# A change to a kernel

A Trainium2 kernel in raw Bass. Each change is traced through the code before it is run; then its result is given, and at the end why.

## The inputs

From the reference program:

~~~python
kernel_name = 'mk_xattn_ffn_d1_seqx_r4_8e2e26'
~~~

The reference program's inputs, by name, type and shape:

~~~text
x: float32 [4, 512, 256]
ctx_768: float32 [4, 512, 192]
L0_xattn_Wq: float32 [256, 256]
L0_xattn_bq: float32 [256]
L0_xattn_Wk: float32 [192, 256]
L0_xattn_bk: float32 [256]
L0_xattn_Wv: float32 [192, 256]
L0_xattn_bv: float32 [256]
L0_ffn_Wr: float32 [8, 256]
L0_ffn_W1: float32 [8, 1024, 256]
L0_ffn_b1: float32 [8, 1024]
L0_ffn_W2: float32 [8, 256, 1024]
L0_ffn_b2: float32 [8, 256]
~~~

## The kernel

This version passes the check below. Parts that the changes do not touch are left out, as marked.

~~~python
import math
from contextlib import ExitStack
import concourse.bass as bass
from concourse import mybir
F32 = mybir.dt.float32
F16 = mybir.dt.float16
BF16 = mybir.dt.bfloat16
I32 = mybir.dt.int32
ALU = mybir.AluOpType
ACT = mybir.ActivationFunctionType
AX = mybir.AxisListType
P = 128
B, LQ, D = 4, 512, 256
LK, TXT = 512, 192
E, M = 8, 1024
EPS = 1e-5
LEAST = -3e38
SCALE = float(D) ** -0.5
QT = LQ // P
KT = LK // P
NT = B * QT
DC = D // P
MC = M // P
TXT2 = TXT - P
FEAT = TXT + 1
PART = [P, FEAT - P]
N = NT * P
META = 4
ROW = D + META
TR = 2 * P
REGION = TR + N
UNITS = 2 * E
RING = 4
STAGE = list(range(RING + 1)) + [(u - RING - 1) % RING for u in range(RING + 1, UNITS)]
XBUF = 3
WARM2 = 5
MQ = MC // 4
EARLY = -(-(2 * (B - 1) * LQ - E * (TR - 1)) // TR)
BLOCKS = (2 * N - EARLY * TR + E * (P - 1)) // P
SINGLES = E - 1
PAIRS = (BLOCKS - SINGLES) // 2
LATE = PAIRS + SINGLES
SLOTS = EARLY + LATE
SEG = 2 * E
XB = 2
MB = 4
WARM = 14
def expert_tiles():
    pairs = list(range(EARLY + PAIRS))
    singles = list(range(EARLY + PAIRS, SLOTS))
    alone = EARLY + PAIRS - SINGLES - 1
    return pairs[:alone] + [s for both in zip(pairs[alone:-1], singles) for s in both] + pairs[-1:]
TILES = expert_tiles()
NTILES = len(TILES)
def is_pair(t):
    return TILES[t] < EARLY + PAIRS
def halves(t):
    return 2 if is_pair(t) else 1
def width(t):
    return P * halves(t)
def chunks(t):
    return MQ * 2 // halves(t)
def groups(t):
    return MC // chunks(t)
BEFORE = [sum(halves(k) for k in range(t)) for t in range(NTILES + 1)]
GROUPS = [sum(groups(k) for k in range(t)) for t in range(NTILES + 1)]
def projection_order():
    def steps(name, b, count):
        return [(name, b, k) for k in range(count)]
    values = steps("v", 0, KT)
    order = steps("a", 0, DC) + steps("qb", 0, 1) + values[0:1] + steps("xt", 0, DC)
    order += values[1:3] + steps("q", 0, DC) + values[3:4]
    for b in range(B):
        order += steps("sum", 2 * b, 1)
        if b:
            order += steps("x2t", b - 1, DC)
        if b:
            order += steps("logits", b - 1, 1)
        if b + 1 < B:
            order += steps("xt", b + 1, DC) + steps("q", b + 1, DC)
        if b:
            order += steps("rank", b - 1, 1)
        order += steps("sum", 2 * b + 1, 1)
        if b + 1 < B:
            order += steps("v", b + 1, KT)
    order += steps("x2t", B - 1, DC) + steps("logits", B - 1, 1) + steps("rank", B - 1, 1)
    return {use: n for n, use in enumerate(order)}
def taken_by_vector(use):
    return use[0] in ("rank", "sum", "qb") or use[0:2] == ("v", 0)
def build(nc, x, ctxT, WqT, bq, WkT, WvB, WrT, W1T, b1, W2T, b2, rows, out):
    uses = projection_order()
    with ExitStack() as ctx:
        def psum(name, shape, dt=F32):
            return ctx.enter_context(nc.psum_tensor(name, shape, dt))
        def sem(name):
            return ctx.enter_context(nc.semaphore(name))
        def sb(name, shape, dt=F32, scope=ctx):
            return scope.enter_context(nc.sbuf_tensor(name, shape, dt))
        w1h = sb("w1h", [P, E, DC * M], F16)
        w1l = sb("w1l", [P, E, DC * M], F16)
        w2h = sb("w2h", [P, E, MC * D], F16)
        w2l = sb("w2l", [P, E, MC * D], F16)
        ident = sb("ident", [P, P])
        before = sb("before", [P, P], BF16)
        ones = sb("ones", [P, P], BF16)
        busy = sb("busy", [P, LQ], BF16)
        ones32 = sb("ones32", [P, P])
        half = sb("half", [P, NT])
        euler = sb("euler", [P, QT])
        rank8 = sb("rank8", [P, QT, E])
        token = sb("token", [P, NT], I32)
        lane = sb("lane", [P, 2])
        spare = sb("spare", [P, 2], I32)
        b1_sb = sb("b1_sb", [P, E, MC])
        slot_no = sb("slot_no", [P, EARLY])
        slot_row = sb("slot_row", [P, EARLY])
        slot_min = sb("slot_min", [P, LATE])
        slot_add = sb("slot_add", [P, LATE])
        slot_wide = sb("slot_wide", [P, LATE])
        expert_no = sb("expert_no", [P, E])
        seg_no = sb("seg_no", [P, SEG])
        none = sb("none", [P, SEG])
        sq = sb("sq", [P, UNITS, 2])
        total = sb("total", [P, UNITS, 2])
        bound = sb("bound", [P, UNITS, 2])
        power = sb("power", [P, UNITS, 2], I32)
        up = sb("up", [P, UNITS, 2], I32)
        down = sb("down", [P, UNITS, 2], I32)
        undo = sb("undo", [P, E])
        warm = sb("warm", [P, 2])
        base = sb("base", [P, E])
        nextrow = sb("nextrow", [P, B + 1, E])
        expert_of = sb("expert_of", [P, SLOTS], I32)
        row_of = sb("row_of", [P, SLOTS], I32)
        rank_of = sb("rank_of", [P, SLOTS])
        again = sb("again", [P, SLOTS])
        have, whole, units, pairs = (sb(name, [P, E], I32) for name in ("have", "whole", "units", "pairs"))
        whole_f, last_whole, first_whole, left, took, rest, start_row, odd = (
            sb(name, [P, E]) for name in
            ("whole_f", "last_whole", "first_whole", "left", "took", "rest", "start_row", "odd"))
        lens, last_seg, first_seg, seg_row, seg_end = (
            sb(name, [P, SEG]) for name in ("lens", "last_seg", "first_seg", "seg_row", "seg_end"))
        pair_sum = sb("pair_sum", [P, 1])
        early_hot, early_row = (sb(name, [P, EARLY, E]) for name in ("early_hot", "early_row"))
        early_expert, early_at = (sb(name, [P, EARLY]) for name in ("early_expert", "early_at"))
        late_pos, late_seg, late_at, late_stop, late_offset, late_start, late_back, late_expert = (
            sb(name, [P, LATE]) for name in
            ("late_pos", "late_seg", "late_at", "late_stop", "late_offset", "late_start", "late_back", "late_expert"))
        wr_sb = sb("wr_sb", [P, DC, E])
        x_own = sb("x_own", [P, QT, D])
        xn2 = sb("xn2", [P, QT, D])
        normT = sb("normT", [P, DC, LQ])
        send = [sb(f"send{k}", [P, QT, ROW]) for k in range(2)]
        stats = sb("stats", [P, 2, NT, 6])
        mv = sb("mv", [P, 2, NT, 2])
        vare = sb("vare", [P, 2, NT])
        rstd = sb("rstd", [P, 2, NT])
        lg = sb("lg", [P, QT, E])
        less_top, first_at, first_one, others, second_at, second_one, next_at = (
            sb(name, [P, QT, E]) for name in
            ("less_top", "first_at", "first_one", "others", "second_at", "second_one", "next_at"))
        place_of = sb("place_of", [P, 2, QT, E])
        top, gap, ratio, first8, second8, exp_sum, exp_inv = (
            sb(name, [P, QT]) for name in ("top", "gap", "ratio", "first8", "second8", "exp_sum", "exp_inv"))
        place_sum = sb("place_sum", [P, 2, QT])
        chosen = sb("chosen", [P, QT, E], BF16)
        place = sb("place", [P, B, 2, QT], I32)
        xm = sb("xm", [P, MB, 2, META])
        gates = sb("gates", [P, 4, 2])
        attn = ExitStack()
        def sa(name, shape, dt=F32):
            return sb(name, shape, dt, attn)
        staged = sa("staged", [P, RING, DC * M])
        qT = sa("qT", [P, DC, LQ])
        v_sb = sa("v_sb", [P, KT, D])
        probs = sa("probs", [P, 2, LK])
        probsT = sa("probsT", [P, 2, KT, P])
        bq_sb = sa("bq_sb", [P, DC])
        qb_sb = sa("qb_sb", [P, 2])
# ... lines 180 to 194 left out
        def sm(name, shape, dt=F32):
            return sb(name, shape, dt, moe)
# ... lines 197 to 207 left out
        t_ps = [psum(f"t_ps{i}", [P, 512]) for i in range(2)]
        o_ps = [psum(f"o_ps{i}", [P, 512]) for i in range(2)]
        h_ps = [s_ps[0], s_ps[1], t_ps[0], t_ps[1]]
        y_ps = o_ps
        wqk_in = sem("wqk_in")
        wv_in = sem("wv_in")
# ... lines 214 to 224 left out
        proj_full = sem("proj_full")
# ... lines 226 to 240 left out
        o_full = sem("o_full")
# ... lines 242 to 270 left out
        def bank_of(*use):
            return proj[uses[use] % 2]
        def unit_tiles(u):
            e = u // 2
            return (w1h[:, e, :], w1l[:, e, :]) if u % 2 == 0 else (w2h[:, e, :], w2l[:, e, :])
        def rows_in(t):
            return 16 * (t // XB + 1)
        def metas_in(t):
            return 16 * (t // MB + 1)
        def split_of(t, m):
            return GROUPS[t] + m // chunks(t) + 1
# ... lines 282 to 284 left out
            def load_unit(u):
                earlier = [k for k in range(u) if STAGE[k] == STAGE[u]]
                if earlier:
                    sp.wait_ge(low_ready, earlier[-1] + 1)
                src = W1T[u // 2] if u % 2 == 0 else W2T[u // 2]
                c = DC if u % 2 == 0 else MC
                sp.dma_start(stages[STAGE[u]].rearrange("p (c n) -> p c n", c=c),
                             src.rearrange("(c p) n -> p c n", p=P)).then_inc(staged_in[STAGE[u]], 16)
            def load_ctx(b):
                if b >= 2:
                    sp.wait_ge(s_full, QT * (b - 1))
                sp.dma_start(ctx_sb[b % 2][:, 0, :], ctxT[b, 0:P, :]).then_inc(ctx_in[b % 2], 16)
                sp.dma_start(ctx_sb[b % 2][0:TXT2, 1, :], ctxT[b, P:TXT, :]).then_inc(ctx_in[b % 2], 16)
            def load_x(b):
                if b >= XBUF:
                    sp.wait_ge(xn2_ready, b - XBUF + 1)
                    sp.wait_ge(stored, 16 * (b - XBUF + 1))
                sp.dma_start(x_sb[b % XBUF], x[b].rearrange("(t p) d -> p t d", p=P)).then_inc(x_in[b % XBUF], 16)
# ... lines 303 to 326 left out
            def load_rows(t):
                if t >= XB:
                    sp.wait_ge(h_full, GROUPS[t - XB + 1])
                if t >= MB:
                    sp.wait_ge(added, 16 * BEFORE[t - MB + 1])
                slot, wide = TILES[t], width(t)
                first = sp.value_load(row_of[0:1, slot:slot + 1], min_val=0, max_val=E * REGION - wide)
                sp.dma_start_transpose(xT[:, t % XB, :, 0:wide],
                                       rows[bass.ds(first, wide), 0:D].bitcast(F16)).then_inc(xt_in[t % XB], 16)
                sp.dma_start(xm[:, t % MB, 0:halves(t), :],
                             rows[bass.ds(first, wide), D:ROW].rearrange("(h p) d -> p h d", p=P)).then_inc(meta_in[t % MB], 16)
# ... lines 338 to 356 left out
        def _(pool):
            nc.gpsimd.memset(busy[:], 1.0).then_inc(busy_set, 1)
            nc.gpsimd.memset(ident[:], 0.0).then_inc(prep, 1)
            nc.gpsimd.memset(ones[:], 1.0).then_inc(prep, 1)
# ... lines 361 to 370 left out
            nc.gpsimd.memset(slot_wide[:, PAIRS:LATE], float(P))
            exact = dict(allow_small_or_imprecise_dtypes=True)
            nc.gpsimd.iota(spare[:], pattern=[[P, 2]], base=N, channel_multiplier=1).then_inc(prep, 1)
            pool.wait_ge(prep, 4)
# ... lines 375 to 391 left out
            def rsqrt(which, b, var, done):
                pool.wait_ge(var, b + 1)
                nc.gpsimd.tensor_tensor(rstd[:, which, b * QT:(b + 1) * QT], vare[:, which, b * QT:(b + 1) * QT],
                                        half[:, b * QT:(b + 1) * QT], ALU.pow).then_inc(done, 1)
            def split_rows(b):
                pool.wait_ge(xn2_ready, b + 1)
                if b >= 2:
                    pool.wait_ge(sent[b % 2], 32 * QT * (b // 2))
                if b == 0:
                    pool.wait_ge(pads_set, 16 * E)
                    pool.wait_ge(spare_set, 16)
                high, low = (send[b % 2][:, :, k * (D // 2):(k + 1) * (D // 2)].bitcast(F16) for k in range(2))
                nc.gpsimd.tensor_copy(high, xn2[:]).then_inc(row_split, 1)
                pool.wait_ge(row_split, 2 * b + 1)
                nc.gpsimd.tensor_tensor(low, xn2[:], high, ALU.subtract).then_inc(row_split, 1)
            def second_over_first(b):
                pool.wait_ge(gap_ready, b + 1)
                nc.gpsimd.tensor_tensor(ratio[:], euler[:], gap[:], ALU.pow).then_inc(ratio_ready, 1)
            def send_rows(b, k, tiles=range(QT)):
                pool.wait_ge(gate_ready, b + 1)
                pool.wait_ge(row_split, 2 * (b + 1))
                for q in tiles:
                    pool.indirect_dma_start(out=rows, out_offset=bass.IndirectOffsetOnAxis(ap=place[:, b, k, q:q + 1], axis=0),
                                            in_=send[b % 2][:, q, :], in_offset=None).then_inc(sent[b % 2], 16)
            rsqrt(0, 0, ln_var, ln_rstd)
            for b in range(B):
                last = b == B - 1
                if b:
                    split_rows(b - 1)
                if not last:
                    rsqrt(0, b + 1, ln_var, ln_rstd)
                if not b:
                    pool.wait_ge(prep, 5)
                    for e in range(E):
# ... lines 426 to 429 left out
                if b:
                    second_over_first(b - 1)
                    send_rows(b - 1, 0)
                if not last:
                    rsqrt(1, b, ln2_var, ln2_rstd)
                if b:
                    send_rows(b - 1, 1)
            rsqrt(1, B - 1, ln2_var, ln2_rstd)
            split_rows(B - 1)
            def scatter(t):
                for r in range(halves(t)):
                    pool.wait_ge(y_ready, BEFORE[t] + r + 1)
                    if r == 0:
                        pool.wait_ge(added, 16 * (BEFORE[t] + r))
                    pool.indirect_dma_start(out=out, out_offset=bass.IndirectOffsetOnAxis(
                                                ap=xm[:, t % MB, r, META - 1:META].bitcast(I32), axis=0),
                                            in_=y2[:, t % 2, r, :], in_offset=None, compute_op=ALU.add).then_inc(added, 16)
            second_over_first(B - 1)
            pool.wait_ge(stored, 16 * (B - 1))
            pool.wait_ge(spare_set, 16)
            scatter(0)
            send_rows(B - 1, 0)
            send_rows(B - 1, 1)
            for t in range(1, EARLY):
                scatter(t)
            pool.wait_ge(stored, 16 * B)
            for t in range(EARLY, NTILES):
                scatter(t)
        @block.tensor
        def _(pe):
            pe.wait_ge(busy_set, 1)
            for k in range(WARM):
                nc.tensor.matmul(o_ps[0][:], busy[:, 0:P], busy[:], start=True, stop=True)
            def begin(use):
                n = uses[use]
                if n >= 2:
                    pe.wait_ge(proj_free[n % 2], n // 2)
                return proj[n % 2]
            def taken(use):
                pe.wait_ge(proj_free[uses[use] % 2], uses[use] // 2 + 1)
            def fold():
                pe.wait_ge(wqk_in, 32)
                for c in range(DC):
                    bank = begin(("a", 0, c))
                    for k in range(DC):
                        i = nc.tensor.matmul(bank[:, 0:FEAT], wqT_sb[:, k, c * P:(c + 1) * P], wkT_sb[:, k, 0:FEAT],
                                             start=(k == 0), stop=(k == DC - 1))
                    i.then_inc(proj_full, 1)
                pe.wait_ge(b_in, 32)
                bank = begin(("qb", 0, 0))
                for c in range(2):
                    for k in range(DC):
                        i = nc.tensor.matmul(bank[0:PART[c], c:c + 1], wkT_sb[:, k, c * P:c * P + PART[c]], bq_sb[:, k:k + 1],
                                             start=(k == 0), stop=(k == DC - 1))
                i.then_inc(proj_full, 1)
            def values(b, chunks=range(KT)):
                pe.wait_ge(ctx_in[b % 2], 32 * (b // 2 + 1))
                for k in chunks:
                    bank = begin(("v", b, k))
                    for t in range(2):
                        i = nc.tensor.matmul(bank[:, 0:D], ctx_sb[b % 2][0:PART[t], t, k * P:(k + 1) * P],
                                             wv_sb[0:PART[t], t, :], start=(t == 0), stop=(t == 1))
                    i.then_inc(proj_full, 1)
            def turn_rows(name, b, src):
                for c in range(DC):
                    bank = begin((name, b, c))
                    for q in range(QT):
                        i = nc.tensor.transpose(bank[:, q * P:(q + 1) * P], src[:, q, c * P:(c + 1) * P], ident[:])
                    i.then_inc(proj_full, 1)
            def turn_x(b):
                pe.wait_ge(xn_ready, b + 1)
                turn_rows("xt", b, xn)
            def queries(b):
                taken(("xt", b, 0))
                taken(("xt", b, 1))
                for c in range(2):
                    bank = begin(("q", b, c))
                    for t in range(DC):
                        i = nc.tensor.matmul(bank[0:PART[c], 0:LQ], a_sb[:, t, c * P:c * P + PART[c]], normT[:, t, :],
                                             start=(t == 0), stop=(t == DC - 1))
                    i.then_inc(proj_full, 1)
            def scores(b, q):
                n = QT * b + q
                if q == 0:
                    taken(("q", b, 0))
                    taken(("q", b, 1))
                if n >= 2:
                    pe.wait_ge(p_ready, n - 1)
                for c in range(DC):
                    i = nc.tensor.matmul(s_ps[n % 2][:, 0:LK], qT[0:PART[c], c, q * P:(q + 1) * P], ctx_sb[b % 2][0:PART[c], c, :],
                                         start=(c == 0), stop=(c == DC - 1))
                i.then_inc(s_full, 1)
            def turn_probs(b, q):
                n = QT * b + q
                pe.wait_ge(p_ready, n + 1)
                if n >= 2:
                    pe.wait_ge(pt_ready, n - 1)
                for k in range(KT):
                    i = nc.tensor.transpose(t_ps[n % 2][:, k * P:(k + 1) * P], probs[:, n % 2, k * P:(k + 1) * P], ident[:])
                i.then_inc(t_full, 1)
            def attend(b, q):
                n = QT * b + q
                pe.wait_ge(pt_ready, n + 1)
                if n >= 2:
                    pe.wait_ge(x2_ready, n - 1)
                for k in range(KT):
                    i = nc.tensor.matmul(o_ps[n % 2][:, 0:D], probsT[:, n % 2, k, :], v_sb[:, k, :],
                                         start=(k == 0), stop=(k == KT - 1))
                i.then_inc(o_full, 1)
            def turn_normal(b):
                pe.wait_ge(xn2_ready, b + 1)
                turn_rows("x2t", b, xn2)
            def logits(b):
                pe.wait_ge(wr_in, 16)
                bank = begin(("logits", b, 0))
                taken(("x2t", b, 0))
                taken(("x2t", b, 1))
                for q in range(QT):
                    for c in range(DC):
                        i = nc.tensor.matmul(bank[:, q * E:(q + 1) * E], normT[:, c, q * P:(q + 1) * P],
                                             wr_sb[:, c, :], start=(c == 0), stop=(c == DC - 1))
                i.then_inc(proj_full, 1)
            def ranks(b):
                bank = begin(("rank", b, 0))
                pe.wait_ge(chosen_ready, b + 1)
                m = chosen[:].rearrange("p q e -> p (q e)")
                n = QT * E
                nc.tensor.matmul(bank[:, 0:n], before[:], m, start=True, stop=False, skip_group_check=True)
                for k in range(1, QT):
                    nc.tensor.matmul(bank[:, k * E:n], ones[:], m[:, 0:n - k * E], start=False, stop=False,
                                     skip_group_check=True)
                for k in range(QT):
                    i = nc.tensor.matmul(bank[:, n:n + E], ones[:], m[:, k * E:(k + 1) * E], start=False,
                                         stop=(k == QT - 1), skip_group_check=True)
                i.then_inc(proj_full, 1)
            def add_all(e):
                pe.wait_ge(squared, 2 * (e + 1))
                bank = begin(("sum", e, 0))
                nc.tensor.matmul(bank[:, 0:4], ones32[:], sq[:, 2 * e:2 * e + 2, :].rearrange("p u c -> p (u c)"),
                                 start=True, stop=True).then_inc(proj_full, 1)
            def keep_warm(n):
                for k in range(n):
                    nc.tensor.matmul(o_ps[0][:], busy[:, 0:P], busy[:], start=True, stop=True)
            fold()
            pe.wait_ge(wv_in, 32)
            pe.wait_ge(ones_row, 2)
            values(0, range(0, 1))
            pe.wait_ge(consts, 1)
            keep_warm(WARM2)
            turn_x(0)
            values(0, range(1, 3))
            pe.wait_ge(qb_ready, 1)
            queries(0)
            values(0, range(3, KT))
            pe.wait_ge(b1q_ready, 1)
            for b in range(B):
                last = b == B - 1
                scores(b, 0)
                if not b:
                    add_all(0)
                scores(b, 1)
                if b:
                    add_all(2 * b)
                    turn_normal(b - 1)
                turn_probs(b, 0)
                scores(b, 2)
                if b:
                    logits(b - 1)
                turn_probs(b, 1)
                attend(b, 0)
                scores(b, 3)
                if not last:
                    turn_x(b + 1)
                turn_probs(b, 2)
                attend(b, 1)
                if last:
                    ranks(b - 1)
                    add_all(2 * b + 1)
                else:
                    queries(b + 1)
                turn_probs(b, 3)
                if b and not last:
                    ranks(b - 1)
                attend(b, 2)
                if not last:
                    add_all(2 * b + 1)
                attend(b, 3)
                if not last:
                    values(b + 1)
            def hidden(t, e, piece):
                m, part = piece // 2, piece % 2
                if piece == 0:
                    pe.wait_ge(xt_in[t % XB], rows_in(t))
                group = GROUPS[t] + m // chunks(t)
                if m % chunks(t) == 0 and part == 0 and group >= 4:
                    pe.wait_ge(g_ready, group - 3)
                to = (m % chunks(t)) * width(t)
                for k in range(part * 3, part * 3 + 3):
                    w, x_at = ((w1h, 0), (w1h, DC), (w1l, 0))[k // DC]
                    c = k % DC
                    at = c * M + m * P
                    i = nc.tensor.matmul(h_ps[group % 4][:, to:to + width(t)],
                                         w[:, bass.ds(e, 1), at:at + P].rearrange("p a n -> p (a n)"),
                                         xT[:, t % XB, x_at + c, 0:width(t)],
                                         start=(k == 0), stop=(k == 3 * DC - 1))
                if m % chunks(t) == chunks(t) - 1 and part == 1:
                    i.then_inc(h_full, 1)
            def second(t, e, r, m):
                n = BEFORE[t] + r
                if m == 0 and n >= 2:
                    pe.wait_ge(y_biased, n - 1)
                if r == 0 and m % chunks(t) == 0:
                    pe.wait_ge(gs_ready, split_of(t, m))
                parts = ((gh, w2h), (gh, w2l), (gl, w2h))
                for k, (l, w) in enumerate(parts):
                    i = nc.tensor.matmul(y_ps[n % 2][:, 0:D], l[:, t % 2, m, r * P:(r + 1) * P],
                                         w[:, bass.ds(e, 1), m * D:(m + 1) * D].rearrange("p a n -> p (a n)"),
                                         start=(m == 0 and k == 0), stop=(m == MC - 1 and k == 2))
                if m == MC - 1:
                    i.then_inc(y_full, 1)
            def expert(t):
                slot = TILES[t]
                return pe.value_load(expert_of[0:1, slot:slot + 1], min_val=0, max_val=E - 1)
            pe.wait_ge(tables_ready, 1)
            now = expert(0)
            pe.wait_ge(low_ready, UNITS)
            for piece in range(2 * MC):
                hidden(0, now, piece)
            turn_normal(B - 1)
            logits(B - 1)
            for t in range(NTILES):
                then = None
                if t + 1 < NTILES:
                    if t + 1 == EARLY:
                        pe.wait_ge(tables_ready, 2)
                    then = expert(t + 1)
                    for piece in range(2 * MC):
                        hidden(t + 1, then, piece)
                for r in range(halves(t)):
                    for m in range(MC):
                        second(t, now, r, m)
                    if t == 0 and r == 0:
                        ranks(B - 1)
                now = then
        @block.scalar
        def _(act):
            act.dma_start(bq_sb[:], bq).then_inc(b_in, 16)
            act.dma_start(b1_sb[:], b1).then_inc(b_in, 16)
            def take(use, out_ap, in_ap, bias=None, scale=1.0):
                n = uses[use]
                if taken_by_vector(use):
                    return
                act.wait_ge(proj_full, n + 1)
                if bias is None:
                    nc.scalar.activation(out_ap, in_ap, ACT.Copy, scale=scale).then_inc(proj_free[n % 2], 1)
                else:
                    nc.scalar.activation(out_ap, in_ap, ACT.Identity, bias=bias, scale=scale).then_inc(proj_free[n % 2], 1)
            def soft(b, q):
                n = QT * b + q
                act.wait_ge(max_ready, n + 1)
                if n >= 2:
                    act.wait_ge(t_full, n - 1)
                nc.scalar.activation(probs[:, n % 2, :], s_ps[n % 2][:, 0:LK], ACT.Exp, bias=negmax[:, n:n + 1],
                                     accum_out=rowsum[:, n:n + 1]).then_inc(p_ready, 1)
            def take_turned(b, q):
                n = QT * b + q
                act.wait_ge(t_full, n + 1)
                if n >= 2:
                    act.wait_ge(o_full, n - 1)
                nc.scalar.activation(probsT[:, n % 2, :, :].rearrange("p a b -> p (a b)"), t_ps[n % 2][:],
                                     ACT.Copy).then_inc(pt_ready, 1)
            def square(u):
                act.wait_ge(staged_in[STAGE[u]], 16 * STAGE[0:u + 1].count(STAGE[u]))
                nc.scalar.activation(unit_tiles(u)[u < UNITS - 1].bitcast(BF16), stages[STAGE[u]], ACT.Square,
                                     accum_out=sq[:, u, 0:1]).then_inc(squared, 1)
            def high(u):
                act.wait_ge(scale_ready, u // 2 + 1)
                nc.scalar.activation(unit_tiles(u)[0], stages[STAGE[u]], ACT.Copy,
                                     scale=up[:, u, 0:1].bitcast(F32)).then_inc(high_ready, 1)
            def folded():
                for c in range(DC):
                    take(("a", 0, c), a_sb[:, c, 0:FEAT], bank_of("a", 0, c)[:, 0:FEAT])
            def values(b):
                for k in range(KT):
                    take(("v", b, k), v_sb[:, k, :], bank_of("v", b, k)[:, 0:D])
            def queries(b):
                for c in range(2):
                    take(("q", b, c), qT[0:PART[c], c, :], bank_of("q", b, c)[0:PART[c], 0:LQ],
                         bias=qb_sb[0:PART[c], c:c + 1], scale=SCALE)
            def turned_rows(name, b):
                for c in range(DC):
                    take((name, b, c), normT[:, c, :], bank_of(name, b, c)[:])
            def store(b):
                act.wait_ge(x2_ready, QT * (b + 1))
                if b:
                    act.wait_ge(stored, 16 * b)
                act.dma_start(out[b * LQ:(b + 1) * LQ, :].rearrange("(t p) d -> p t d", p=P),
                              x_sb[b % XBUF]).then_inc(stored, 16)
            def take_logits(b):
                take(("logits", b, 0), lg[:].rearrange("p a b -> p (a b)"), bank_of("logits", b, 0)[:, 0:QT * E])
# ... lines 730 to 736 left out
            for b in range(B):
                u = QT * b
                last = b == B - 1
                soft(b, 0)
                if not b:
                    high(0)
                soft(b, 1)
# ... lines 744 to 760 left out
                else:
                    square(u + 2)
                if b and not last:
                    high(u + 1)
                soft(b, 3)
                if not last:
                    turned_rows("xt", b + 1)
                take_turned(b, 2)
                if not last:
                    square(u + 3)
                    queries(b + 1)
# ... lines 772 to 779 left out
                high(u + 2)
                if not last:
                    values(b + 1)
                high(u + 3)
                store(b)
                if not last:
                    square(u + 5)
            nc.scalar.activation(warm[:, 1:2], warm[:, 0:1], ACT.Gelu).then_inc(warmed, 1)
# ... lines 788 to 811 left out
        def _(dve):
            links = [0]
            def link(ins):
                links[0] += 1
                ins.then_inc(chain, 1)
                dve.wait_ge(chain, links[0])
            def set_out():
                dve.wait_ge(b_in, 32)
                dve.wait_ge(consts, 1)
                link(nc.vector.tensor_tensor(b1q[:], b1_sb[:], b1_sb[:], ALU.mult))
                link(nc.vector.tensor_scalar(b1q[:], b1q[:], 4.0, None, ALU.mult))
                nc.vector.tensor_reduce(sq[:].rearrange("p (e k) c -> p e k c", k=2)[:, :, 0, 1], b1q[:], AX.X,
                                        ALU.add).then_inc(b1q_ready, 1)
                link(nc.vector.tensor_copy(nextrow[:, 0, :], base[:]))
            def query_bias():
                n = uses["qb", 0, 0]
                dve.wait_ge(proj_full, n + 1)
                nc.vector.tensor_scalar(qb_sb[:, 0:1], proj[n % 2][:, 0:1], SCALE, None, ALU.mult).then_inc(qb_ready, 1)
                nc.vector.tensor_scalar(qb_sb[0:PART[1], 1:2], proj[n % 2][0:PART[1], 1:2], SCALE, None,
                                        ALU.mult).then_inc(proj_free[n % 2], 1)
            def first_values(chunks):
                for k in chunks:
                    n = uses["v", 0, k]
                    dve.wait_ge(proj_full, n + 1)
                    nc.vector.tensor_copy(v_sb[:, k, :], proj[n % 2][:, 0:D]).then_inc(proj_free[n % 2], 1)
            def aggregate(which, b, ready, done):
                dve.wait_ge(ready, QT * (b + 1))
                for q in range(QT):
                    i = nc.vector.bn_aggr(mv[:, which, QT * b + q, :], stats[:, which, QT * b + q, :])
                link(i)
                tiles = slice(QT * b, QT * (b + 1))
                nc.vector.tensor_scalar(vare[:, which, tiles], mv[:, which, tiles, 1], EPS, None, ALU.add).then_inc(done, 1)
            def normal(which, b, q, dst, src):
                n = QT * b + q
                return nc.vector.tensor_scalar(dst, src, mv[:, which, n, 0:1], rstd[:, which, n:n + 1],
                                               ALU.subtract, ALU.mult)
            def ln1_moments(b):
                dve.wait_ge(x_in[b % XBUF], 16 * (b // XBUF + 1))
                for q in range(QT):
                    nc.vector.bn_stats(stats[:, 0, QT * b + q, :], x_sb[b % XBUF][:, q, :]).then_inc(stats1_ready, 1)
                aggregate(0, b, stats1_ready, ln_var)
            def ln1_apply(b):
                dve.wait_ge(ln_rstd, b + 1)
                if b:
                    dve.wait_ge(proj_full, uses["xt", b - 1, 1] + 1)
                for q in range(QT):
                    i = normal(0, b, q, xn[:, q, :], x_sb[b % XBUF][:, q, :])
                i.then_inc(xn_ready, 1)
            def ln2_apply(b):
                dve.wait_ge(ln2_rstd, b + 1)
                if b:
                    dve.wait_ge(proj_full, uses["x2t", b - 1, 1] + 1)
                    dve.wait_ge(row_split, 2 * b)
                for q in range(QT):
                    i = normal(1, b, q, xn2[:, q, :], x_sb[b % XBUF][:, q, :])
                i.then_inc(xn2_ready, 1)
            def row_max(b, q):
                n = QT * b + q
                dve.wait_ge(s_full, n + 1)
                nc.vector.tensor_reduce(negmax[:, n:n + 1], s_ps[n % 2][:, 0:LK], AX.X, ALU.max,
                                        negate=True).then_inc(max_ready, 1)
            def invert(b, q):
                n = QT * b + q
                dve.wait_ge(p_ready, n + 1)
                nc.vector.reciprocal(rowinv[:, n:n + 1], rowsum[:, n:n + 1]).then_inc(inv_ready, 1)
            def residual(b, q):
                n = QT * b + q
                dve.wait_ge(inv_ready, n + 1)
                dve.wait_ge(o_full, n + 1)
                nc.vector.scalar_tensor_tensor(out=x_sb[b % XBUF][:, q, :], in0=o_ps[n % 2][:, 0:D], scalar=rowinv[:, n:n + 1],
                                               in1=x_sb[b % XBUF][:, q, :], op0=ALU.mult, op1=ALU.add).then_inc(x2_ready, 1)
                dve.wait_ge(x2_ready, n + 1)
                nc.vector.bn_stats(stats[:, 1, n, :], x_sb[b % XBUF][:, q, :]).then_inc(stats2_ready, 1)
            def scale(e):
                n = uses["sum", e, 0]
                both = slice(2 * e, 2 * e + 2)
                sums = proj[n % 2][:, 0:4].rearrange("p (u c) -> p u c", c=2)
                dve.wait_ge(proj_full, n + 1)
                nc.vector.tensor_copy(total[:, both, :], sums).then_inc(proj_free[n % 2], 1)
                dve.wait_ge(proj_free[n % 2], n // 2 + 1)
                nc.vector.tensor_scalar(bound[:, both, 0], total[:, both, 0], 2.0, 2.0 ** -100, ALU.mult, ALU.max)
                link(nc.vector.scalar_tensor_tensor(out=bound[:, both, 1], in0=total[:, both, 0], scalar=4.0 * D,
                                                    in1=total[:, both, 1], op0=ALU.mult, op1=ALU.add))
                link(nc.vector.tensor_scalar(power[:, both, :], bound[:, both, :].bitcast(I32), 24, None, ALU.logical_shift_right))
                nc.vector.tensor_scalar(up[:, both, :], power[:, both, :], -2.0 ** 23, 205 * 2.0 ** 23, ALU.mult,
                                        ALU.add).then_inc(scale_ready, 1)
                link(nc.vector.tensor_scalar(down[:, both, :], power[:, both, :], 2.0 ** 23, 49 * 2.0 ** 23, ALU.mult, ALU.add))
            def low(u, parts=(0, 1)):
                dve.wait_ge(high_ready, u + 1)
                hi, lo = unit_tiles(u)
                for k in parts:
                    n = slice(k * M, (k + 1) * M)
                    i = nc.vector.scalar_tensor_tensor(out=lo[:, n], in0=stages[STAGE[u]][:, n], scalar=up[:, u, 0:1].bitcast(F32),
                                                       in1=hi[:, n], op0=ALU.mult, op1=ALU.subtract)
                if 1 in parts:
                    i.then_inc(low_ready, 1)
            def wide(a):
                return a.unsqueeze(2).to_broadcast([P, QT, E])
            def route_logits(b):
                n = uses["logits", b, 0]
                dve.wait_ge(proj_free[n % 2], n // 2 + 1)
                link(nc.vector.tensor_reduce(top[:], lg[:], AX.X, ALU.max))
                link(nc.vector.tensor_tensor(less_top[:], lg[:], wide(top[:]), ALU.subtract))
            def route_first(b):
                link(nc.vector.scalar_tensor_tensor(out=first_at[:], in0=less_top[:], scalar=0.0, in1=rank8[:],
                                                    op0=ALU.is_equal, op1=ALU.mult))
                link(nc.vector.tensor_reduce(first8[:], first_at[:], AX.X, ALU.max))
                link(nc.vector.tensor_tensor(first_one[:], rank8[:], wide(first8[:]), ALU.is_equal))
            def route_second(b):
                link(nc.vector.scalar_tensor_tensor(out=others[:], in0=first_one[:], scalar=LEAST,
                                                    in1=less_top[:], op0=ALU.mult, op1=ALU.add))
                nc.vector.tensor_reduce(gap[:], others[:], AX.X, ALU.max).then_inc(gap_ready, 1)
                dve.wait_ge(gap_ready, b + 1)
                link(nc.vector.tensor_tensor(second_at[:], others[:], wide(gap[:]), ALU.is_equal))
                link(nc.vector.tensor_tensor(second_at[:], second_at[:], rank8[:], ALU.mult))
                link(nc.vector.tensor_reduce(second8[:], second_at[:], AX.X, ALU.max))
                link(nc.vector.tensor_tensor(second_one[:], rank8[:], wide(second8[:]), ALU.is_equal))
                nc.vector.tensor_tensor(chosen[:], first_one[:], second_one[:], ALU.add).then_inc(chosen_ready, 1)
            def route_gates(b):
                if b >= 2:
                    dve.wait_ge(sent[b % 2], 32 * QT * (b // 2))
                if b == 0:
                    dve.wait_ge(pads_set, 16 * E)
                    dve.wait_ge(spare_set, 16)
                to = send[b % 2][:, :, D:ROW]
                nc.vector.tensor_copy(to[:, :, 2], first8[:])
                nc.vector.tensor_copy(to[:, :, 3].bitcast(I32), token[:, QT * b:QT * (b + 1)])
                dve.wait_ge(ratio_ready, b + 1)
                link(nc.vector.tensor_scalar(exp_sum[:], ratio[:], 1.0, None, ALU.add))
                link(nc.vector.reciprocal(exp_inv[:], exp_sum[:]))
                nc.vector.tensor_copy(to[:, :, 0], exp_inv[:])
                nc.vector.tensor_tensor(to[:, :, 1], ratio[:], exp_inv[:], ALU.mult)
            def route_places(b):
                n = uses["rank", b, 0]
                bank = proj[n % 2]
                dve.wait_ge(proj_full, n + 1)
                ahead = nextrow[:, b, :].unsqueeze(1).to_broadcast([P, QT, E])
                link(nc.vector.tensor_tensor(next_at[:], bank[:, 0:QT * E].rearrange("p (q e) -> p q e", e=E), ahead, ALU.add))
                nc.vector.tensor_tensor(nextrow[:, b + 1, :], bank[:, QT * E:QT * E + E], nextrow[:, b, :],
                                        ALU.add).then_inc(proj_free[n % 2], 1)
                nc.vector.tensor_tensor(place_of[:, 0], next_at[:], first_one[:], ALU.mult)
                link(nc.vector.tensor_tensor(place_of[:, 1], next_at[:], second_one[:], ALU.mult))
                link(nc.vector.tensor_reduce(place_sum[:], place_of[:], AX.X, ALU.add))
                nc.vector.tensor_copy(place[:, b, :, :], place_sum[:]).then_inc(gate_ready, 1)
            for k in range(2):
                nc.vector.memset(ctx_sb[k][TXT2:TXT2 + 1, 1, :], 1.0).then_inc(ones_row, 1)
            ln1_moments(0)
            ln1_apply(0)
            query_bias()
            first_values(range(0, 3))
            set_out()
            first_values(range(3, KT))
            for b in range(B):
                u = QT * b
                last = b == B - 1
                row_max(b, 0)
                if not b:
                    scale(0)
                else:
                    low(u - 1, (0,))
                row_max(b, 1)
                if b:
                    scale(2 * b)
                    low(u - 1, (1,))
                row_max(b, 2)
                if not last:
                    ln1_moments(b + 1)
                invert(b, 0)
                if not last:
                    ln1_apply(b + 1)
                residual(b, 0)
                row_max(b, 3)
                if b:
                    route_logits(b - 1)
                    route_first(b - 1)
                    route_second(b - 1)
                if not last:
                    low(u)
                invert(b, 1)
                residual(b, 1)
                if not last:
                    low(u + 1)
                if b:
                    route_gates(b - 1)
                    route_places(b - 1)
                if last:
                    scale(2 * b + 1)
                    low(u)
                invert(b, 2)
                residual(b, 2)
                if not last:
                    scale(2 * b + 1)
                else:
                    low(u + 1)
                invert(b, 3)
                residual(b, 3)
                if not last:
                    aggregate(1, b, stats2_ready, ln2_var)
                    low(u + 2)
                    ln2_apply(b)
            def per_slot(a, n, k):
                return a.unsqueeze(2).to_broadcast([P, n, k])
            def per_part(a, n, k):
                return a.unsqueeze(1).to_broadcast([P, n, k])
            def early_table():
                link(nc.vector.tensor_tensor(have[:], nextrow[:, B - 1, :], base[:], ALU.subtract))
                link(nc.vector.tensor_scalar(whole[:], have[:], TR.bit_length() - 1, None, ALU.logical_shift_right))
                link(nc.vector.tensor_copy(whole_f[:], whole[:]))
                link(nc.vector.tensor_tensor_scan(last_whole[:], whole_f[:], none[:, 0:E], 0.0, ALU.add, ALU.add))
                link(nc.vector.tensor_tensor(first_whole[:], last_whole[:], whole_f[:], ALU.subtract))
                link(nc.vector.tensor_tensor(early_hot[:], per_slot(slot_no[:], EARLY, E), per_part(last_whole[:], EARLY, E), ALU.is_ge))
                link(nc.vector.tensor_reduce(early_expert[:], early_hot[:], AX.X, ALU.add))
                nc.vector.tensor_copy(expert_of[:, 0:EARLY], early_expert[:])
                nc.vector.tensor_scalar(rank_of[:, 0:EARLY], early_expert[:], -1.0, float(E), ALU.mult, ALU.add)
                link(nc.vector.scalar_tensor_tensor(out=start_row[:], in0=first_whole[:], scalar=-float(TR), in1=base[:],
                                                    op0=ALU.mult, op1=ALU.add))
                link(nc.vector.tensor_tensor(early_hot[:], per_slot(early_expert[:], EARLY, E), per_part(expert_no[:], EARLY, E), ALU.is_equal))
                link(nc.vector.tensor_tensor(early_row[:], early_hot[:], per_part(start_row[:], EARLY, E), ALU.mult))
                link(nc.vector.tensor_reduce(early_at[:], early_row[:], AX.X, ALU.add))
                nc.vector.tensor_tensor(row_of[:, 0:EARLY], early_at[:], slot_row[:], ALU.add).then_inc(tables_ready, 1)
                link(nc.vector.tensor_scalar(left[:], first_whole[:], -1.0, float(EARLY), ALU.mult, ALU.add))
                link(nc.vector.scalar_tensor_tensor(out=took[:], in0=left[:], scalar=0.0, in1=whole_f[:],
                                                    op0=ALU.max, op1=ALU.min))
                link(nc.vector.scalar_tensor_tensor(out=rest[:], in0=took[:], scalar=float(TR), in1=base[:],
                                                    op0=ALU.mult, op1=ALU.add))
            def late_table():
                end = nextrow[:, B, :]
                link(nc.vector.scalar_tensor_tensor(out=have[:], in0=end, scalar=float(P - 1), in1=rest[:],
                                                    op0=ALU.add, op1=ALU.subtract))
                nc.vector.tensor_scalar(units[:], have[:], P.bit_length() - 1, None, ALU.logical_shift_right)
                link(nc.vector.tensor_scalar(pairs[:], have[:], P.bit_length(), None, ALU.logical_shift_right))
                nc.vector.tensor_copy(odd[:], units[:])
                link(nc.vector.tensor_scalar(lens[:, 0:E], pairs[:], 2.0, None, ALU.mult))
                nc.vector.tensor_reduce(pair_sum[:], lens[:, 0:E], AX.X, ALU.add)
                link(nc.vector.tensor_tensor(lens[:, E:SEG], odd[:], lens[:, 0:E], ALU.subtract))
                nc.vector.tensor_scalar(pair_sum[:], pair_sum[:], 0.5, None, ALU.mult)
                link(nc.vector.tensor_tensor_scan(last_seg[:], lens[:], none[:], 0.0, ALU.add, ALU.add))
                link(nc.vector.tensor_tensor(first_seg[:], last_seg[:], lens[:], ALU.subtract))
                link(nc.vector.scalar_tensor_tensor(out=late_pos[:], in0=slot_min[:], scalar=pair_sum[:], in1=slot_add[:],
                                                    op0=ALU.min, op1=ALU.add))
                link(nc.vector.tensor_tensor(late_hot[:], per_slot(late_pos[:], LATE, SEG), per_part(last_seg[:], LATE, SEG), ALU.is_ge))
                nc.vector.tensor_tensor(odd[:], lens[:, 0:E], first_seg[:, E:SEG], ALU.subtract)
                nc.vector.scalar_tensor_tensor(out=seg_row[:, 0:E], in0=first_seg[:, 0:E], scalar=-float(P), in1=rest[:],
                                               op0=ALU.mult, op1=ALU.add)
                link(nc.vector.tensor_reduce(late_seg[:], late_hot[:], AX.X, ALU.add))
                nc.vector.scalar_tensor_tensor(out=seg_row[:, E:SEG], in0=odd[:], scalar=float(P), in1=rest[:],
                                               op0=ALU.mult, op1=ALU.add)
                link(nc.vector.tensor_scalar(late_seg[:], late_seg[:], float(SEG - 1), None, ALU.min))
                nc.vector.tensor_copy(seg_end[:].rearrange("p (k e) -> p k e", k=2), per_part(end, 2, E))
                link(nc.vector.tensor_tensor(late_hot[:], per_slot(late_seg[:], LATE, SEG), per_part(seg_no[:], LATE, SEG), ALU.is_equal))
                nc.vector.tensor_tensor(late_row[:], late_hot[:], per_part(seg_row[:], LATE, SEG), ALU.mult)
                link(nc.vector.tensor_tensor(late_end[:], late_hot[:], per_part(seg_end[:], LATE, SEG), ALU.mult))
                nc.vector.tensor_reduce(late_at[:], late_row[:], AX.X, ALU.add)
                link(nc.vector.tensor_reduce(late_stop[:], late_end[:], AX.X, ALU.add))
                nc.vector.scalar_tensor_tensor(out=late_offset[:], in0=late_pos[:], scalar=float(P), in1=late_at[:],
                                               op0=ALU.mult, op1=ALU.add)
                link(nc.vector.tensor_tensor(late_stop[:], late_stop[:], slot_wide[:], ALU.subtract))
# ... lines 1069 to 1083 left out
            def split(t, s, e):
                dve.wait_ge(g_ready, GROUPS[t] + s + 1)
                m, n = slice(s * chunks(t), (s + 1) * chunks(t)), slice(0, width(t))
                by = up[:, bass.ds(e * 2, 1), 1:2].rearrange("p a n -> p (a n)").bitcast(F32)
                nc.vector.tensor_scalar(gh[:, t % 2, m, n], g[:, m, n], by, None, ALU.mult).then_inc(g_high, 1)
                dve.wait_ge(g_high, GROUPS[t] + s + 1)
                nc.vector.scalar_tensor_tensor(out=gl[:, t % 2, m, n], in0=g[:, m, n], scalar=by, in1=gh[:, t % 2, m, n],
                                               op0=ALU.mult, op1=ALU.subtract).then_inc(gs_ready, 1)
            def gate(t):
                dve.wait_ge(meta_in[t % MB], metas_in(t))
                slot, n = TILES[t], slice(0, halves(t))
                rank = rank_of[:, slot:slot + 1]
                first, second, choice = (xm[:, t % MB, n, c] for c in range(3))
                nc.vector.scalar_tensor_tensor(out=gates[:, 0, n], in0=choice, scalar=rank, in1=first,
                                               op0=ALU.is_equal, op1=ALU.mult)
                link(nc.vector.scalar_tensor_tensor(out=gates[:, 1, n], in0=choice, scalar=rank, in1=second,
                                                    op0=ALU.not_equal, op1=ALU.mult))
                link(nc.vector.tensor_tensor(gates[:, 2, n], gates[:, 0, n], gates[:, 1, n], ALU.add))
                nc.vector.scalar_tensor_tensor(out=gates[:, 3, n], in0=lane[:, n], scalar=again[:, slot:slot + 1],
                                               in1=gates[:, 2, n], op0=ALU.is_ge, op1=ALU.mult).then_inc(gated, 1)
            def result(t, r, e):
                dve.wait_ge(y_full, BEFORE[t] + r + 1)
                nc.vector.scalar_tensor_tensor(out=y1[:, r, :], in0=y_ps[(BEFORE[t] + r) % 2][:, 0:D], scalar=undo[:, bass.ds(e, 1)],
                                               in1=b2_sb[:, bass.ds(e, 1), :].rearrange("p a n -> p (a n)"),
                                               op0=ALU.mult, op1=ALU.add).then_inc(y_biased, 1)
                dve.wait_ge(y_biased, BEFORE[t] + r + 1)
                nc.vector.tensor_scalar(y2[:, t % 2, r, :], y1[:, r, :], gates[:, 3, r:r + 1], None,
                                        ALU.mult).then_inc(y_ready, 1)
            def results_begin(t):
                gate(t)
                if t >= 2:
                    dve.wait_ge(added, 16 * BEFORE[t - 1])
                dve.wait_ge(gated, t + 1)
            def expert(t):
                slot = TILES[t]
                return dve.value_load(expert_of[0:1, slot:slot + 1], min_val=0, max_val=E - 1)
# ... lines 1120 to 1148 left out
def kernel(x, ctx_768, L0_xattn_Wq, L0_xattn_bq, L0_xattn_Wk, L0_xattn_bk, L0_xattn_Wv, L0_xattn_bv,
# ... lines 1150 to 1153 left out
    def lay(a, *axes):
        a = np.asarray(a)
        return np.ascontiguousarray(a.transpose(*axes) if axes else a)
# ... lines 1157 to 1170 left out
    args = [nc.dram_tensor(n, a.shape, mybir.dt.from_np(a.dtype), kind="ExternalInput").ap() for n, a in arrays.items()]
    out = nc.dram_tensor("out", (N + TR, D), F32, kind="ExternalOutput").ap()
    rows = nc.dram_tensor("rows", (E * REGION, ROW), F32).ap()
# ... lines 1174 to 1177 left out
~~~

## The check

Each version is built for the chip and then run in the instruction-level simulator with its race detector on. The run must end, and the outputs must be finite and agree with the reference within bounds. A version can fail by a data race, a semaphore race, a deadlock, NaN or inf, wrong values, a read of memory that it has not written, or a refusal by the build. The simulator fills memory that was never written with NaN and refuses most reads of bytes that still belong to an earlier tile.

## Change 1, to the kernel above

~~~diff
--- before.py
+++ after.py
@@ -33,7 +33,6 @@
 RING = 4
 STAGE = list(range(RING + 1)) + [(u - RING - 1) % RING for u in range(RING + 1, UNITS)]
 XBUF = 3
-WARM2 = 5
 MQ = MC // 4
 EARLY = -(-(2 * (B - 1) * LQ - E * (TR - 1)) // TR)
 BLOCKS = (2 * N - EARLY * TR + E * (P - 1)) // P
@@ -69,9 +68,11 @@
         return [(name, b, k) for k in range(count)]
     values = steps("v", 0, KT)
     order = steps("a", 0, DC) + steps("qb", 0, 1) + values[0:1] + steps("xt", 0, DC)
-    order += values[1:3] + steps("q", 0, DC) + values[3:4]
+    order += values[1:2] + steps("q", 0, DC) + values[2:3]
     for b in range(B):
         order += steps("sum", 2 * b, 1)
+        if not b:
+            order += values[3:4]
         if b:
             order += steps("x2t", b - 1, DC)
         if b:
@@ -529,6 +530,9 @@
                 i.then_inc(t_full, 1)
             def attend(b, q):
                 n = QT * b + q
+                if not n:
+                    taken(("v", 0, KT - 2))
+                    taken(("v", 0, KT - 1))
                 pe.wait_ge(pt_ready, n + 1)
                 if n >= 2:
                     pe.wait_ge(x2_ready, n - 1)
@@ -567,20 +571,16 @@
                 bank = begin(("sum", e, 0))
                 nc.tensor.matmul(bank[:, 0:4], ones32[:], sq[:, 2 * e:2 * e + 2, :].rearrange("p u c -> p (u c)"),
                                  start=True, stop=True).then_inc(proj_full, 1)
-            def keep_warm(n):
-                for k in range(n):
-                    nc.tensor.matmul(o_ps[0][:], busy[:, 0:P], busy[:], start=True, stop=True)
             fold()
             pe.wait_ge(wv_in, 32)
             pe.wait_ge(ones_row, 2)
             values(0, range(0, 1))
             pe.wait_ge(consts, 1)
-            keep_warm(WARM2)
             turn_x(0)
-            values(0, range(1, 3))
+            values(0, range(1, 2))
             pe.wait_ge(qb_ready, 1)
             queries(0)
-            values(0, range(3, KT))
+            values(0, range(2, 3))
             pe.wait_ge(b1q_ready, 1)
             for b in range(B):
                 last = b == B - 1
@@ -588,6 +588,8 @@
                 if not b:
                     add_all(0)
                 scores(b, 1)
+                if not b:
+                    values(0, range(3, KT))
                 if b:
                     add_all(2 * b)
                     turn_normal(b - 1)
@@ -958,9 +960,9 @@
             ln1_moments(0)
             ln1_apply(0)
             query_bias()
-            first_values(range(0, 3))
+            first_values(range(0, 1))
             set_out()
-            first_values(range(3, KT))
+            first_values(range(1, 3))
             for b in range(B):
                 u = QT * b
                 last = b == B - 1
@@ -970,6 +972,8 @@
                 else:
                     low(u - 1, (0,))
                 row_max(b, 1)
+                if not b:
+                    first_values(range(3, KT))
                 if b:
                     scale(2 * b)
                     low(u - 1, (1,))
~~~

### Trace

**Step 1, the hunks in order.**
- Constant `WARM2` goes.
- `projection_order`: v1 stays after xt, v2 moves behind q, v3 moves behind `sum 0`. This touches use numbers, the `proj` banks, `proj_full` and `proj_free`.
- `attend`: for n = 0 only, two `taken` waits on `proj_free`.
- `keep_warm` and its call go (matmuls into `o_ps[0]`). The PE prologue issues v1, q, v2.
- PE loop: v3 is issued after `scores(0, 1)`.
- Vector prologue: v0, then `set_out`, then v1 and v2.
- Vector loop: v3 is copied after `row_max(0, 1)`.

**Step 2, use numbers against PE issue order.** The new list is a0=0, a1=1, qb=2, v0=3, xt0=4, xt1=5, v1=6, q0=7, q1=8, v2=9, sum0=10, v3=11, then xt(1)=12,13, q(1)=14,15, sum1=16, v(1)=17..20. The old list had v2=7, q=8,9, v3=10, sum0=11, xt(1)=12. So both reach 12 at the same use, and everything later keeps its number. PE issues `fold` (0,1,2), `values(0, range(0, 1))` (3), `turn_x(0)` (4,5), `values(0, range(1, 2))` (6), `queries(0)` (7,8), `values(0, range(2, 3))` (9), `scores(0,0)`, `add_all(0)` (10), `scores(0,1)`, `values(0, range(3, KT))` (11), and later `turn_x(1)` (12,13). The issue order equals the numbering, so `proj_full` reaches n+1 exactly at use n.

**Step 3, bank reuse through `begin`.** It waits `proj_free[n % 2] >= n // 2`.
- n=6 (bank 0): needs 3, from a0 (ACT), qb (Vector), xt0 (ACT).
- n=7 (bank 1): needs 3, from a1, v0, xt1.
- n=8 (bank 0): needs 4; the fourth is v1, copied by Vector.
- n=9 (bank 1): needs 4; the fourth is q0, taken by ACT.
- n=10 (bank 0): needs 5; the fifth is q1.
- n=11 (bank 1): needs 5; the fifth is v2.
- n=12 (bank 0): needs 6; the sixth is sum0's copy to `total`.
- n=13 (bank 1): needs 6; the sixth is v3's copy.

Could two consumers increment one `proj_free` in either order, so a wait is met by the wrong one? Use n+2 is not written until n's release is counted, and its consumer waits on `proj_full` for n+2. The increments of each parity are therefore chained, whichever engine makes them.

**Step 4, who takes v0 to v3.** `taken_by_vector` still holds for `("v", 0)`, so ACT's `take` returns for them. Vector's copies are `range(0, 1)`, `range(1, 3)` and `range(3, KT)` with KT = 4, so 0, 1, 2, 3, each once. No chunk is lost or doubled.

**Step 5, does Vector's new prologue deadlock?** Vector runs `query_bias` (proj_full 3), v0 (4), `set_out`, v1 (7), v2 (10), then `row_max(0,0)`. PE at q1 (n=8) now waits for v1's copy, which sits behind `set_out`. `set_out` waits `b_in` 32, from two DMAs at the head of ACT, and `consts` 1. The producer of `consts` is in lines left out. In the base version PE waited on `consts` before `turn_x(0)`, and Vector reached `set_out` only after copying v1 and v2, which PE issues after that. A completing base run therefore had `consts` independent of anything behind that point. Its waits are unchanged here. v2 on Vector needs PE's n=9, which needs q0 taken by ACT; ACT's `queries` take needs only `proj_full` 8. PE's `b1q_ready` is met by `set_out`, already passed. No cycle in the prologue.

**Step 6, ACT's bias for q.** `qb_sb` is written by `query_bias`; column 0 increments `qb_ready`, column 1 increments `proj_free[0]` to 2. PE waits `qb_ready` before q, and `begin` for n=4 waited `proj_free[0] >= 2`. Both columns are thus complete before q is even issued, and ACT reads after `proj_full` 8.

**Step 7, the first loop trip.** PE: `scores(0,0)` takes q0 (`proj_free[1] >= 4`) and q1 (`proj_free[0] >= 5`), then sum0, `scores(0,1)`, v3, `turn_probs(0,0)` and so on. Vector: `row_max(0,0)` (s_full 1), `scale(0)` (proj_full 11), `row_max(0,1)` (s_full 2), v3 (proj_full 12), `row_max(0,2)` (s_full 3). PE's order of those signals is s_full 1, proj_full 11, s_full 2, proj_full 12, s_full 3: the same sequence. ACT's `high(0)` between `soft(0,0)` and `soft(0,1)` waits `scale_ready` 1, given by `scale(0)`. PE's v3 needs only v2's copy, which Vector did before the loop. So v3 cannot block `turn_probs(0,0)`. `add_all(0)` waits `squared` 2; those ACT squares sit in lines left out, but no wait of theirs is changed by a line of the diff.

`scale(0)` waits `proj_free[0] >= 6` for its own release: a0, qb, xt0, v1, q1, sum0 make six. It resolves.

**Step 8, v_sb before `attend(0,0)`.** The read covers all four chunks `v_sb[:, k, :]`. v0 (n=3) is counted by begin(5), v1 (n=6) by begin(8). `taken(("v", 0, 2))` is `proj_free[1] >= 5` and `taken(("v", 0, 3))` is `proj_free[1] >= 6`. Releases on bank 1 are a1, v0, xt1, q0, v2, v3: the sixth is v3, and n=13 is not yet issued. The waits name exactly the writes needed. Vector reaches v3 after `row_max(0,1)`, without waiting on `attend`, so the wait ends. Later attends follow on PE's queue.

Rewrites: `v_sb` is overwritten for b=1 by ACT after `proj_full` 18 and up, issued behind `attend(0,3)`; the Trainium skill's tensor-engine page has MATMULs completing in program order, so those reads have ended.

**Step 9, late read of ctx_sb[0].** v3 now reads `ctx_sb[0]` after `scores(0,1)`. The overwrite is `load_ctx(2)`, which waits `s_full` 4, raised by `scores(0,3)`, behind v3 on PE. `ones_row` and `wv_in` were awaited earlier. What else may reuse `wv_sb` is in declarations left out; it is read for b=1..3 as well.

**Step 10, PSUM neighbours.** sum0 in bank 0 is read by Vector while PE may write v3 in bank 1: separate `proj` tensors, and the names total eight full banks (`proj`, `s_ps`, `t_ps`, `o_ps`). The Trainium skill's PSUM page asks for semaphores by bank; step 3 supplies them. v3 and `normT`/`xn` are unrelated: `ln1_apply(1)` waits `proj_full` 6, still xt1.

**Step 11, the removed warm block.** `pe.wait_ge(consts, 1)` stays, so `ident` is still ordered before `turn_x`. The removed matmuls carried no increment and only overwrote `o_ps[0]`; `attend(0,0)` opens with `start=(k == 0)`. No other call of `keep_warm` remains in the PE block. `WARM` remains for the first loop.

**Step 12, weighing.** No fault was met. The riskiest new access is `attend(0,0)` reading `v_sb[:, 3, :]`, which Vector now writes late; `taken(("v", 0, KT - 1))` closes it. The remaining doubt lies in the omitted ACT prologue and the omitted aliases. The forecast is a pass.

Verdict before the run: it passes the check (chance of passing: 95 in 100).

### Result

The version passed the check. It also gave the right result on a Trainium2 chip.

## Why change 1 passed

A near version failed with a data race:

~~~text
RaceCondition: Single-core race (core 0)
READ(v_sb) without proper synchronization with prior op WRITE(v_sb) which is DVE instruction #33, but this READ is only synchronized with DVE instructions through #32.
Prior Instruction I-9872 : DVE TensorCopy wait:S[proj_full]>=12 out=[dt.float32@v_sb_set+768:[[1024, 128], [1, 256]]] in=[dt.float32@proj1_set:[[512, 128], [1, 256]]]  update:S[proj_free1]++1
[cut]
~~~

From that version to this one:

~~~diff
--- before.py
+++ after.py
@@ -531,4 +531,7 @@
             def attend(b, q):
                 n = QT * b + q
+                if not n:
+                    taken(("v", 0, KT - 2))
+                    taken(("v", 0, KT - 1))
                 pe.wait_ge(pt_ready, n + 1)
                 if n >= 2:
~~~

The weak point is `attend(0, 0)`, whose loop reads `v_sb[:, k, :]` up to k = 3. Vector used to run `first_values(range(3, KT))` before `row_max(0, 0)`, so the chain `max_ready`, `p_ready`, `t_full`, `pt_ready` that PE waits on also covered that copy.

The copy now follows `row_max(b, 1)`. Before `attend(0, 0)`, `turn_probs(0, 1)` waits `p_ready` 2, which reaches back to `row_max(0, 1)` and no further. In the near version this fits the message: the READ is ordered through DVE #32, likely `row_max(0, 1)`, while #33 is the TensorCopy that waits `proj_full` 12, reads `proj1` and writes `v_sb` at +768, chunk 3. The message, as far as it is printed, does not name the reading instruction; it is likely the k = 3 matmul of `attend(0, 0)`.

`taken(("v", 0, KT - 1))` closes it. Use 11 gives `proj_free[1] >= 6`, counted by a1, v0, xt1, q0, v2 and v3 itself. The line for `KT - 2` asks only for 5, which `begin` of use 11 had already awaited.

The rule comes from the message and from the Trainium skill's architecture page: engines run in parallel and are ordered only through semaphores.

The trace in hindsight. Step 8 decided it: the sixth release on `proj_free[1]` is v3's copy, so the new wait covers the late write of `v_sb[:, 3, :]`. The recounts in steps 2, 3 and 7 hold: uses 9, 10 and 11, and waits of 5 and 6. Step 8 did not show why `pt_ready` alone falls short, which the near run supplies. Steps 5 (`consts`), 7 (`squared`), 9 (reuse of `wv_sb`) and 10 (the bank total) leaned on left-out lines; the simulator pass settles them for the checker, and the right result on the chip is one run there.

To carry over. When a producer's copy is moved later past an instruction whose semaphore chain used to cover it, follow each wait of the consumer back to the last producer instruction it reaches, and check that a wait still covers the moved copy, as here one that counts the copy itself.
